# A change to a kernel

A Trainium2 kernel in raw Bass. Each change is traced through the code before it is run; then its result is given, and at the end why.

## The inputs

From the reference program:

~~~python
kernel_name = 'mk_gps_d1_gnn_r8_3b8bc5'
~~~

The reference program's inputs, by name, type and shape:

~~~text
x: float32 [1250, 512]
src: int32 [20000]
dst: int32 [20000]
edge_type_2: int32 [20000]
L0_gnn_basis1: float32 [30, 512, 512]
L0_gnn_att1: float32 [2, 30]
L0_gnn_gate_w1: float32 [2, 512, 1]
L0_gnn_root1: float32 [512, 512]
L0_gnn_bias1: float32 [512]
L0_gnn_basis2: float32 [30, 512, 512]
L0_gnn_att2: float32 [2, 30]
L0_gnn_gate_w2: float32 [2, 512, 1]
L0_gnn_root2: float32 [512, 512]
L0_gnn_bias2: float32 [512]
L0_mix_ln1_g: float32 [2, 512]
L0_mix_ln1_b: float32 [2, 512]
L0_mix_ln2_g: float32 [2, 512]
L0_mix_ln2_b: float32 [2, 512]
L0_mix_Wq: float32 [2, 512, 512]
L0_mix_bq: float32 [2, 512]
L0_mix_Wk: float32 [2, 512, 512]
L0_mix_bk: float32 [2, 512]
L0_mix_Wv: float32 [2, 512, 512]
L0_mix_bv: float32 [2, 512]
L0_mix_Wo: float32 [2, 512, 512]
L0_mix_bo: float32 [2, 512]
L0_mix_proj: float32 [2, 256, 64]
L0_mix_W1: float32 [2, 512, 2048]
L0_mix_b1: float32 [2, 2048]
L0_mix_W2: float32 [2, 2048, 512]
L0_mix_b2: float32 [2, 512]
L0_ffn_Wq: float32 [512, 1024]
L0_ffn_bq: float32 [1024]
L0_ffn_keys: float32 [8, 2, 256, 64]
L0_ffn_w_down: float32 [65536, 512]
L0_ffn_w_up: float32 [65536, 512]
~~~

## The kernel

This version passes the check below. Parts that the changes do not touch are left out, as marked.

~~~python
import itertools
from contextlib import ExitStack
import concourse.bass as bass
from concourse import mybir
F32 = mybir.dt.float32
I32 = mybir.dt.int32
U32 = mybir.dt.uint32
ALU = mybir.AluOpType
ACT = mybir.ActivationFunctionType
AX = mybir.AxisListType.X
ds = bass.ds
NODES, DIM, EDGES = 1250, 512, 20000
P = 125
TILES = NODES // P
# ... lines 15 to 23 left out
CELLS = RELS * NODES * NODES
# ... lines 25 to 28 left out
PKH, NKEYS, TOPK, HALF = 8, 256, 8, 64
SLOTS = PKH * TOPK
# ... lines 31 to 36 left out
def build(nc, a, out):
    with ExitStack() as ctx:
        def sb(name, shape, dt=F32):
            return ctx.enter_context(nc.sbuf_tensor(name, shape, dt))
        def sem(name):
            return ctx.enter_context(nc.semaphore(name))
# ... lines 43 to 59 left out
        ident = sb("ident", [128, 128])
# ... lines 61 to 70 left out
        qv = sb("qv", [128, 10200])
        stage = sb("stage", [128, 5120])
# ... lines 73 to 76 left out
        mv = sb("mv", [P, TILES, 2])
        rs = sb("rs", [P, 4, TILES])
        small = sb("small", [P, 408])
        psum = [ctx.enter_context(nc.psum_tensor(f"bank{i}", [128, 512], F32)) for i in range(8)]
        def view(region, at, shape, parts=128):
            n = 1
            for s in shape:
                n *= s
            v = region[0:parts, at:at + n]
            if len(shape) == 2:
                v = v.rearrange("p (a b) -> p a b", a=shape[0])
            if len(shape) == 3:
                v = v.rearrange("p (a b c) -> p a b c", a=shape[0], b=shape[1])
            return v
# ... lines 91 to 121 left out
        w2_sb = view(big, 8192, [HC, DIM])
        act_t = view(big, 16384, [HH, PT])
        WREL_B = 5100
        wrel = qv[:, :].rearrange("p (l k) -> p l k", l=2)[:, :, 0:4096].rearrange("p l (r k) -> p l r k", r=2)
        zrel = view(big, 0, [COLT, DIM], P)
        xroot = view(big, 10240, [TILES, DIM], P)
        x1 = view(big, 15360, [TILES, DIM], P)
        wflat = wreg[:, :, :].rearrange("p a b -> p (a b)")
        slabs = [region[0:P, 0:5000].rearrange("p (s c r) -> p s c r", s=2, c=COLT) for region in (wflat, qv)]
        root_sb = wflat[:, 5120:7168].rearrange("p (k n) -> p k n", k=KC)
        gx = view(stage, 0, [2, DIM], P)
        gx_t = view(stage, 1024, [2, 4 * P])
        gate = small[:, 400:404].rearrange("p (j r) -> p j r", j=2)
        keys_t = wflat[:, 4096:6144].rearrange("p (h n) -> p h n", h=PKH)
# ... lines 136 to 142 stand in the diff
        y1_t = view(stage, 512, [KC, P])
        a1_t = view(stage, 1012, [ACTS, P])
        o1 = view(stage, 3024, [DIM], P)
        o1_t = view(stage, 4048, [4 * P])
        ROW = 2 * DIM
# ... lines 148 to 154 stand in the diff
        top_v = view(qv, 3072, [PKH, 2, TOPK], P)
        top_i = qv[0:P, 3200:3328].bitcast(U32).rearrange("p (h s k) -> p h s k", h=PKH, s=2)
        top_f = view(qv, 3328, [PKH, 2, TOPK], P)
        sums = view(qv, 2048, [PKH, TOPK * TOPK], P)
        pick = view(qv, 2560, [PKH, TOPK, TOPK], P)
        best_v = view(qv, 3456, [PKH, TOPK], P)
        best_i = qv[0:P, 3520:3584].bitcast(U32).rearrange("p (h k) -> p h k", h=PKH)
        best_hi = qv[0:P, 3584:3648].bitcast(U32)
        best_lo = qv[0:P, 3648:3712].bitcast(U32)
        hi_f = view(qv, 3712, [PKH * TOPK], P)
        lo_f = view(qv, 3776, [PKH * TOPK], P)
        pick_a = view(qv, 3840, [SLOTS], P)
        pick_b = view(qv, 3904, [SLOTS], P)
        q1_t = view(qv, 3968, [KC, P])
        xrep = view(qv, 4480, [4, DIM])
        slots_of = [qv[:, 512 + SLOTS * n:512 + SLOTS * n + SLOTS].bitcast(I32) for n in range(2)]
        probs_of = [view(qv, 640 + SLOTS * n, [SLOTS]) for n in range(2)]
        inner = view(qv, 768, [SLOTS])
        slot_f = view(qv, 832, [SLOTS], P)
        slot_i = qv[0:P, 3712:3712 + SLOTS].bitcast(I32)
        prob_e = view(qv, 3776, [SLOTS], P)
        prob = view(qv, 896, [PKH, TOPK], P)
        prob_s = view(qv, 960, [PKH], P)
        iota8 = view(qv, 968, [TOPK], P)
        s_xin = sem("x_loaded")
        s_const = sem("constants_made")
        s_edge = sem("edges_loaded")
        s_cell = sem("cells_step")
        s_cellp = sem("cells_transposed")
        s_cellsb = sem("cells_t_copied")
        s_cellw = sem("cells_t_written")
        s_cellb = sem("cells_broadcast")
        s_code = sem("edge_code_made")
        s_idx = sem("edge_index_made")
        s_adjz = sem("adjacency_zeroed")
        s_adj = [sem(f"group_added_{n}") for n in range(2)]
        s_sum = sem("copies_added")
        s_ln = sem("ln0_step")
        s_xnw = sem("xn_written")
        s_att = sem("att_loaded")
        s_h = sem("h_stored_and_loaded")
        s_q = sem("q_stored_and_loaded")
# ... lines 197 to 209 left out
        def rsqrt_steps(dve, s, n, src, c0, w, row=0):
# ... lines 211 to 214 left out
            nc.vector.tensor_scalar(yi, vi, -0.5, MAGIC, ALU.mult, ALU.add).then_inc(s, 1)
            n += 2
            for _ in range(NEWTON):
                yield
                dve.wait_ge(s, n)
                nc.vector.tensor_tensor(t, y, y, ALU.mult).then_inc(s, 1)
                dve.wait_ge(s, n + 1)
                nc.vector.tensor_tensor(t, t, v, ALU.mult).then_inc(s, 1)
                dve.wait_ge(s, n + 2)
                nc.vector.tensor_scalar(t, t, -0.5, 1.5, ALU.mult, ALU.add).then_inc(s, 1)
                dve.wait_ge(s, n + 3)
                nc.vector.tensor_tensor(y, y, t, ALU.mult).then_inc(s, 1)
# ... lines 227 to 234 left out
        def setup_pool():
            nc.gpsimd.memset(ident[:, :], 0.0).then_inc(s_const, 1)
# ... lines 237 to 253 left out
        def adjacency_pool(pool):
# ... lines 255 to 265 left out
            for n in range(SUMS):
                rows = slice(272 * n, min(272 * n + 272, CELLS // 1250))
                nc.gpsimd.dma_start(adj_rows[rows, :], adj_b_rows[rows, :], accum_op=ALU.add, max_dma_last_dim=5000).then_inc(s_sum, 16)
        def setup_sp(sp):
            for rows in ROWS:
                sp.dma_start(h[rows, :, :], tok(a["x"])[rows, :, :]).then_inc(s_xin, 16)
# ... lines 272 to 280 left out
            for rows in ROWS:
                sp.dma_start(tok(xn_d)[rows, :, :], h[rows, :, :]).then_inc(s_xnw, 16)
            sp.wait_ge(s_const, 7)
            for n in range(5):
                for rows, count in zip(ROWS, (112, P - 112)):
                    for zero in (adj_zero, adj_b_zero):
                        sp.dma_start(zero[n][rows, :, :], zbuf[rows, :].unsqueeze(1).to_broadcast([count, 4, CELLS // (20 * P)])).then_inc(s_adjz, 16)
            sp.wait_ge(s_adjz, 5 * 64)
            wo_load_sp(sp, 0)
        def setup_dve(dve):
# ... lines 291 to 296 left out
            nc.vector.tensor_scalar(e_f[:, 2, :], e_f[:, 2, :], 0.0, float(NODES), ALU.not_equal, ALU.mult).then_inc(s_cell, 1)
# ... lines 298 to 300 left out
            for n, row in enumerate((0, 2)):
                nc.vector.tensor_scalar(e_q[:, n, :], e_f[:, row, :], 4195.0, None, ALU.mult).then_inc(s_cell, 1)
            dve.wait_ge(s_cell, 5)
            nc.vector.tensor_scalar(e_q, e_q, 19, None, ALU.logical_shift_right).then_inc(s_cell, 1)
            nc.vector.scalar_tensor_tensor(e_f[:, 0, :], e_f[:, 2, :], float(COLT * P), e_f[:, 0, :], ALU.mult, ALU.add).then_inc(s_cell, 1)
# ... lines 306 to 308 left out
            nc.vector.tensor_tensor(e_f[:, 1, :], e_f[:, 1, :], e_f[:, 2, :], ALU.subtract).then_inc(s_cell, 1)
            dve.wait_ge(s_cell, 9)
            nc.vector.scalar_tensor_tensor(cell, e_f[:, 1, :], float(COLT * P * P - P), e_f[:, 0, :], ALU.mult, ALU.add).then_inc(s_cell, 1)
# ... lines 312 to 315 left out
            for t in range(TILES):
                nc.vector.bn_aggr(mv[:, t, :], st6[:, t, :]).then_inc(s_ln, 1)
# ... lines 318 to 320 left out
            for t in range(TILES):
                nc.vector.tensor_scalar(h[:, t, :], h[:, t, :], mv[:, t, 0:1], rs[:, 0, t:t + 1], ALU.subtract, ALU.mult).then_inc(s_ln, 1)
        def merge_dve(dve, i, first, count):
            dve.wait_ge(s_cellb, 16)
            for n in range(first, first + count):
                part = big[0:P, ds(i * 4096 + P * n, P)]
                nc.vector.scalar_tensor_tensor(part, part, cell[:, ds(i * CHUNK + n, 1)], wmask,
                                               ALU.is_equal, ALU.mult, accum_out=code[:, ds(i * CHUNK + n, 1)]).then_inc(s_code, 1)
        def edge_index_dve(dve, i):
# ... lines 330 to 335 left out
            nc.vector.tensor_tensor(trash[:, some], trash[:, some], cell[:, some], ALU.subtract).then_inc(s_idx, 1)
            dve.wait_ge(s_idx, 4 * i + 2)
            nc.vector.tensor_tensor(trash[:, some], trash[:, some], flag[:, some], ALU.mult).then_inc(s_idx, 1)
            dve.wait_ge(s_idx, 4 * i + 3)
            nc.vector.tensor_tensor(e_idx[:, some], trash[:, some], cell[:, some], ALU.add).then_inc(s_idx, 1)
        def setup_pe(pe):
# ... lines 342 to 344 left out
            nc.tensor.transpose(psum[0][0:GROUPS - 128, 128:128 + P], cell[:, 128:GROUPS], ident[0:P, 0:P]).then_inc(s_cellp, 1)
# ... lines 346 to 351 left out
        m = {name: sem("mix_" + name) for name in ADDS}
        s_comb = sem("bases_added")
        s_comb0 = sem("relation_sums_zeroed")
        s_basis = [sem(f"basis_ring_{n}") for n in range(3)]
        s_half = sem("half_bases_added")
        HRING = 4
        s_hload = [sem(f"half_basis_ring_{n}") for n in range(HRING)]
# ... lines 359 to 398 left out
        def bases_sp(sp, l=0):
# ... lines 400 to 408 left out
        def ln1_dve(dve, l):
# ... lines 410 to 413 left out
            for t in range(TILES):
                nc.vector.bn_aggr(mv[:, t, :], st6[:, t, :]).then_inc(m["stat"], 1)
# ... lines 416 to 418 left out
        def attn1_dve(dve, l):
            dve.wait_ge(m["pjT"], l * ADDS["pjT"] + 1)
            for s in range(2):
                rows = slice(64 * s, 64 * s + 64)
                nc.vector.memset(projbd[rows, FEATS * (1 - s):FEATS * (2 - s)], 0.0).then_inc(m["pjS"], 1)
                nc.vector.tensor_scalar(projbd[rows, FEATS * s:FEATS * s + FEATS], psum[7][rows, 0:FEATS], NORM, None,
                                        ALU.mult).then_inc(m["pjS"], 1)
# ... lines 426 to 492 left out
        def attn1_pe(pe, l):
# ... lines 494 to 535 left out
            def unit(i, n):
# ... lines 537 to 540 left out
                for e in range(2):
                    for s in range(2):
                        rows = slice(64 * s, 64 * s + 64)
# ... lines 544 to 590 left out
        def attn1_act(act, l):
# ... lines 592 to 598 left out
            for i in range(PAIRS + 1):
                for c in range(KC):
# ... lines 601 to 607 left out
                    if i:
                        if l == 1 and i == 3 and c == 0:
                            act.wait_ge(g_sem[1]["st"], 16 * PAIRS)
                        for s in range(2):
                            act.wait_ge(m["kmx"], l * ADDS["kmx"] + (i - 1) * 8 + 2 * c + s + 1)
                            nc.scalar.activation(kdash[:, 2 * (i - 1) + c // 2, :].rearrange("p (u e s m) -> p u e s m", u=2, e=2, s=2)[:, c % 2, :, s, :],
                                                 two(psum[unit_bank(c, s)][0:P, :]), ACT.Copy).then_inc(m["kd"], 1)
                if i + 1 < PAIRS:
                    scale(i + 1)
                if i < PAIRS:
                    act.wait_ge(m["dg_mm"], l * ADDS["dg_mm"] + i + 1)
                    nc.scalar.activation(dgs, psum[0][:, 0:2 * PT], ACT.Copy).then_inc(m["dgc"], 1)
        T_BANKS = (4, 5, 2, 3)
        def attn2_act(act, l):
# ... lines 622 to 629 left out
            for b in (1, 3):
                act.wait_ge(m["ctx_pe"], l * ADDS["ctx_pe"] + b + 1)
                nc.scalar.activation(ctx_t[:, 512 * b:512 * b + 512], psum[b][0:HD + 1, :], ACT.Copy).then_inc(m["cTa"], 1)
# ... lines 633 to 658 left out
        def attn3_dve(dve, l):
            UNITS = KC * attended(l)
            def normalize(T, b):
                dve.wait_ge(m["o_pe"], l * ADDS["o_pe"] + 2 * T + b + 1)
                got = psum[4 + b][0:P, 0:4 * (HD + 1)].rearrange("p (h d) -> p h d", h=4)
                nc.vector.reciprocal(rden[:, T % 2, 4 * b:4 * b + 4].unsqueeze(2), got[:, :, HD:HD + 1]).then_inc(m["rd"], 1)
                dve.wait_ge(m["rd"], l * ADDS["rd"] + 2 * T + b + 1)
                nc.vector.tensor_tensor(o_sb[:, T % 2, 256 * b:256 * b + 256].rearrange("p (h d) -> p h d", h=4), got[:, :, 0:HD],
                                        rden[:, T % 2, 4 * b:4 * b + 4].unsqueeze(2).to_broadcast([P, 4, HD]), ALU.mult).then_inc(m["o"], 1)
# ... lines 668 to 672 left out
            for n in range(UNITS + 10):
                if n < UNITS:
# ... lines 675 to 678 left out
                    nc.vector.scalar_tensor_tensor(qneg[:, n % 4, :], qmax[:, n % 4, :], -1.0, diag[:, T, 0, 2 * c:2 * c + 2],
                                                   ALU.mult, ALU.subtract).then_inc(m["qn"], 1)
# ... lines 681 to 697 left out
                if n >= 13 and n % 4 == 1:
                    T = (n - 13) // 4
                    dve.wait_ge(m["ln2"], l * ADDS["ln2"] + 2 * T + 1)
                    nc.vector.bn_aggr(mv[:, T, :], st6[:, T, :]).then_inc(m["ln2"], 1)
        def attn3_act(act, l):
# ... lines 703 to 705 left out
            for n in range(UNITS + 5):
# ... lines 707 to 713 left out
                if n == 1:
                    if l == 0:
                        act.wait_ge(s_idx, 4 * PAIRS)
                    for b in (1, 3):
                        act.wait_ge(m["cT_pe"], l * ADDS["cT_pe"] + b + 1)
                        to, got = context_out(b)
                        nc.scalar.activation(to, got, ACT.Copy).then_inc(m["ctx"], 1)
                if n >= 8 and n % 4 == 0:
                    T = (n - 8) // 4
                    act.wait_ge(m["oT_pe"], l * ADDS["oT_pe"] + T + 1)
                    nc.scalar.activation(o_t[:, T % 2, :], psum[3][:, 0:4 * P], ACT.Copy).then_inc(m["oT"], 1)
            if l == 0:
                act.wait_ge(m["qd_pe"], UNITS)
                for at in (0, WREL_B):
                    nc.scalar.activation(qv[:, at:at + 4096].rearrange("p (a b) -> p a b", b=128), zeros[:, :].unsqueeze(1).to_broadcast([128, 32, 128]),
                                         ACT.Copy).then_inc(s_comb0, 1)
# ... lines 730 to 803 left out
        def norm2(dve, l, i):
            dve.wait_ge(m["y2_pe"], l * ADDS["y2_pe"] + i * KC + KC)
            for j in range(2):
                nc.vector.tensor_scalar(zst[:, j, :], sq1(h[:, ds(i * 2 + j, 1), :]), sq1(mv[:, ds(i * 2 + j, 1), 0:1]), rs[:, 3, ds(i * 2 + j, 1)],
                                        ALU.subtract, ALU.mult).then_inc(m["z2"], 1)
# ... lines 809 to 815 left out
        def mlp_dve(dve):
# ... lines 817 to 823 left out
            def combine(i, blocks):
                for n in blocks:
                    dve.wait_ge(s_basis[n % BRING], i * (16 * BLOCKS // BRING) + 16 * (n // BRING) + 16)
                    dve.wait_ge(s_comb, i * (2 * BLOCKS) + 2 * n + 2 * BRING)
                    for r in range(RELS):
                        nc.vector.scalar_tensor_tensor(wrel[:, 0, r, :], wreg[:, n % BRING, :], att_b[:, 0, ds(i * BLOCKS + (r * BASES + n), 1)],
                                                       wrel[:, 0, r, :], ALU.mult, ALU.add).then_inc(s_comb, 1)
# ... lines 831 to 886 left out
        def mlp_act(act):
            ffn_scale_act(act, 0, 0)
            with act.Fori(0, PAIRS - 1) as i:
                ffn_gelu_act(act, 0, i)
                ffn_scale_act(act, 0, i + 1)
# ... lines 892 to 898 stand in the diff
        AGG_BANKS = (4, 7)
        b_g = b_v
        xin = view(stage, 2024, [2, DIM], P)
        def gcn_sp(sp, gl):
# ... lines 903 to 910 left out
            if gl == 0:
                sp.wait_ge(s_xnw, 32)
                sp.wait_ge(m["y2_pe"], KC + KC * PAIRS)
                for t in range(2):
                    sp.dma_start(gx[:, t, :], tok(xn_d)[:, t, :]).then_inc(s_gx[t], 16)
# ... lines 916 to 919 left out
            if gl == 0:
                for t in range(2, TILES):
                    sp.wait_ge(g["xT_pe"], t - 1)
                    sp.dma_start(gx[:, t % 2, :], tok(xn_d)[:, t, :]).then_inc(s_gx[t % 2], 16)
            def load_slab(t):
                flat = slabs[gl][:, t % 2, :, :].rearrange("p c r -> p (c r)")
                for rows in ROWS:
                    sp.dma_start(flat[rows, :], adj_t[t, rows, :]).then_inc(s_slab[gl][t % 2], 16)
# ... lines 928 to 949 left out
        def gcn_turn_pe(pe, gl, t):
            g = g_sem[gl]
            if gl == 0:
                pe.wait_ge(s_gx[t % 2], 16 * (t // 2) + 16)
# ... lines 954 to 957 left out
            for k in range(KC):
                rows = gx[:, t % 2, 128 * k:128 * k + 128] if gl == 0 else x1[:, t, 128 * k:128 * k + 128]
# ... lines 960 to 1006 left out
        def gcn_act(act, gl):
            g = g_sem[gl]
            def turned(t):
                act.wait_ge(g["xT_pe"], t + 1)
                nc.scalar.activation(gx_t[:, t % 2, :], psum[t % 2][:, 0:4 * P], ACT.Copy).then_inc(g["xT"], 1)
# ... lines 1012 to 1031 left out
        def half_bases_dve(dve, first, count):
            for n in range(first, first + count):
# ... lines 1034 to 1037 left out
                for r in range(RELS):
                    to = wrel[:, 1, r, at:at + 1024]
                    nc.vector.scalar_tensor_tensor(to, half_ring[n % HRING], att_b[:, 1, r * BASES + n // 2:r * BASES + n // 2 + 1], to,
                                                   ALU.mult, ALU.add).then_inc(s_half, 1)
# ... lines 1042 to 1064 left out
        p_w, p_keys, p_keysT, p_keysS, p_res, p_h, p_ln, p_x, p_xT_pe, p_xT, p_q_pe, p_q, p_s_pe, p_top, p_exp, p_slots, p_dot, p_diag, p_up, p_out = (
            sem("mem_" + n) for n in ("weights keys keysT_pe keys_placed residual_in h ln x xT_pe xT q_pe q s_pe top exp slots dots_done "
                                      "weights_placed rows_added taken").split())
        f_z, f_y_pe, f_y, f_f1_pe, f_f1, f_f2_pe, f_h = (sem("ffn1_" + n) for n in "z y_pe y f1_pe f1 f2_pe h".split())
        late_from = {name: ADDS[name] + held + PRE * count for name, held, count in (
# ... lines 1070 to 1077 stand in the diff
        QB = 4
        LN3 = 2 + RSQ
        LN4 = 2 + RSQ
# ... lines 1081 to 1087 stand in the diff
        QUERY_AT = [4 + hh - hh // 2 for hh in range(PKH)]
        SCORE_AT = [10 + 4 * hh for hh in range(PKH)]
        SEARCH_AT = SCORE_AT[0] + 1
# ... lines 1091 to 1097 stand in the diff
        LATE_DVE = [2, 5, 8, 10, 11, 16, 22, 22, 23, 24, 25, 25, 26, 26] + [61, 61, 62, 62, 63, 63, 63, 63, 63]
        LATE_ACT = [2, 4, 5, 7, 8, 10, 11, 13, 18, 28] + [0] * HC
        def landed(t, s):
            return 16 * ((t * SLOTS + s) // RING + 1)
        def column(s):
            return SLOTS // 4 * (s % 4) + s // 4
        def place(t, s):
            return (t * SLOTS + s) % RING
        def h_of(T):
            return h[:, T % HBUFS, :]
        def pieces():
            out = [("f1", n) for n in range(3)]
            for k in range(HC):
                out.append(("f2", k))
                if k + 3 < HC:
                    out.append(("f1", k + 3))
# ... lines 1114 to 1119 stand in the diff
                    for e in range(4):
                        sp.dma_start(to[WIDE * e:WIDE * e + count, 16 * g:16 * g + 16],
                                     what[WIDE * g:WIDE * g + count, 16 * e:16 * e + 16]).then_inc(done, 16)
            def slots_spread(t):
                sp.wait_ge(p_found, 2 * t + 1)
# ... lines 1125 to 1127 left out
                sp.wait_ge(p_found, 2 * t + 2)
                if t:
                    sp.wait_ge(p_probs, SPREAD * t)
                spread(probs_of[t % 2], prob_e, p_probs)
# ... lines 1132 to 1139 left out
            sp.wait_ge(g_sem[1]["st"], 16 * PAIRS)
            sp.dma_start(res_p, tok(res_d)[:, 0, :]).then_inc(p_res, 16)
            sp.wait_ge(s_q, 16 * (TILES - PRE))
            sp.dma_start(q1_t.rearrange("p c n -> p (c n)"), q_d[PRE]).then_inc(s_q, 16)
# ... lines 1144 to 1149 stand in the diff
                    sp.wait_ge(p_h, t + 2)
                    sp.dma_start(res_p, tok(res_d)[:, t + 2, :]).then_inc(p_res, 16)
                if t:
                    sp.wait_ge(p_out, t)
                    sp.dma_start(tok(out)[:, t - 1, :], acc).then_inc(s_out, 16)
                    if t + 3 < TILES:
                        sp.wait_ge(s_h, 16 * t)
                        sp.dma_start(h_of(t + 3), tok(h_d)[:, t + 3, :]).then_inc(s_h, 16)
                if t + 3 < TILES:
                    sp.wait_ge(m["qd_pe"], late_from["qd_pe"] + KC * (t + 1))
                    sp.wait_ge(s_q, 16 * (TILES - PRE) + 16 * (t + 1))
# ... lines 1161 to 1166 stand in the diff
        def mem_pool(pool):
            pool.wait_ge(m["hat"], ATTENDED)
            pool.wait_ge(s_h, 16)
            for t in range(TILES):
                pool.wait_ge(p_slots, SPREAD * (t + 1))
                for s in range(SLOTS):
                    if t * SLOTS + s >= RING:
                        pool.wait_ge(p_up, t * SLOTS + s - RING + 1)
# ... lines 1175 to 1177 left out
        def mem_pe(pe):
# ... lines 1179 to 1181 left out
            def keys_turn():
                pe.wait_ge(p_keys, 16 * 2 * PKH)
                pe.wait_ge(f_f1, HC)
                for u in range(2 * PKH):
                    mm = nc.tensor.transpose(psum[KEY_BANKS[u // 4]][:, 128 * (u % 4):128 * (u % 4) + 128], keys_st[:, u, :], ident[:, :])
                mm.then_inc(p_keysT, 1)
                pe.wait_ge(p_keysS, 4)
                pe.wait_ge(p_w, 32)
            def front(t):
                pe.wait_ge(p_x, t + 1)
# ... lines 1192 to 1198 stand in the diff
                for hh in range(PKH):
                    if hh == QB and gelus[0]:
                        pe.wait_ge(f_f1, gelus[0])
                    for k in range(KC):
# ... lines 1203 to 1206 left out
                    yield
                asked[0] = PKH * (t + 1)
                for hh in range(PKH):
                    pe.wait_ge(p_q, t * PKH + hh + 1)
# ... lines 1211 to 1217 stand in the diff
                    mm.then_inc(p_s_pe, 1)
                    yield
            def attend(T):
                k4 = KC * (T - PRE)
# ... lines 1222 to 1228 left out
                def turn(u):
# ... lines 1230 to 1234 left out
                    for q in range(4):
                        mm = nc.tensor.transpose(psum[2][:, P * q:P * q + P], qfeat[:, u % 2, 128 * q:128 * q + 128], ident[0:P, 0:P])
# ... lines 1237 to 1316 left out
            def row(t, s):
# ... lines 1318 to 1320 left out
                nc.tensor.matmul(psum[7][WIDE * g:WIDE * g + WIDE, :], wsel[:, s % DRING, :], ring[place(t, s)][:, DIM:ROW], start=(s < 4), stop=(s >= SLOTS - 4),
                                 skip_group_check=True).then_inc(p_up, 1)
            def late(n):
                if n >= 0 and n % 4 == 3:
# ... lines 1325 to 1341 stand in the diff
            second = mlp(1)
            for _ in range(8):
                next(second)
            ahead = front(0)
            for _ in range(1 + PKH):
                next(ahead)
            for _ in range(PKH):
                next(ahead)
                for _ in range(3):
# ... lines 1351 to 1369 stand in the diff
                        next(later, None)
                    late(t * SLOTS + s - LAG)
                for _ in ahead:
                    pass
                for _ in later:
                    pass
            for n in range(LAG):
                late(TILES * SLOTS - LAG + n)
        def mem_act(act):
            def attend(T):
# ... lines 1380 to 1395 left out
                nc.scalar.activation(o1_t, psum[2][:, 0:4 * P], ACT.Copy).then_inc(m["oT"], 1)
# ... lines 1397 to 1407 left out
            def turned(t):
                act.wait_ge(p_xT_pe, t + 1)
                nc.scalar.activation(xl_t, psum[0][:, 0:4 * P], ACT.Copy).then_inc(p_xT, 1)
            def biased(t, b):
                act.wait_ge(p_q_pe, 2 * t + b + 1)
                for hh in range(QB * b, QB * b + QB):
                    nc.scalar.activation(pq_t[:, hh, :], psum[b][:, P * (hh % QB):P * (hh % QB) + P], ACT.Identity,
                                         bias=c_bqf[:, hh:hh + 1]).then_inc(p_q, 1)
            def exps(t):
# ... lines 1417 to 1427 stand in the diff
                    act.wait_ge(p_up, t * SLOTS + s - DRING + 1)
                nc.scalar.activation(wsel[:, s % DRING, :], mask, ACT.Relu, scale=inner[:, s:s + 1]).then_inc(p_diag, 1)
            act.wait_ge(s_const, CONSTS)
            for _ in mlp(0):
                pass
            act.wait_ge(p_keysT, 1)
            act.wait_ge(p_w, 32)
            for b in range(4):
                nc.scalar.activation(keys_t[:, 2 * b:2 * b + 2, :], psum[KEY_BANKS[b]][:, :].rearrange("p (h m) -> p h m", h=2), ACT.Copy).then_inc(p_keysS, 1)
            second = mlp(1)
            for _ in range(1 + 5):
                next(second)
            turned(0)
            biased(0, 0)
            biased(0, 1)
            for _ in second:
# ... lines 1444 to 1459 stand in the diff
                        if s == QUERY_AT[QB - 1] + 1:
                            biased(t + 1, 0)
                        if s == QUERY_AT[PKH - 1] + 1:
# ... lines 1463 to 1465 left out
                    for _ in range(LATE_ACT.count(s)):
                        next(later, None)
                for _ in later:
                    pass
        TOPN = 4 * PKH + 2 + 2 * PKH + 4 + 6 + 1 + 2
        def top(dve, t):
            n = t * TOPN
            for hh in range(PKH):
                dve.wait_ge(p_s_pe, t * PKH + hh + 1)
                for s in range(2):
                    nc.vector.max(top_v[:, hh, s, :], psum[3 + s][0:P, 0:NKEYS]).then_inc(p_top, 1)
                n += 2
                yield
                for s in range(2):
                    dve.wait_ge(p_top, n)
                    nc.vector.max_index(top_i[:, hh, s, :], top_v[:, hh, s, :], psum[3 + s][0:P, 0:NKEYS]).then_inc(p_top, 1)
                    yield
                n += 2
            dve.wait_ge(p_top, n)
            nc.vector.tensor_copy(top_f, top_i).then_inc(p_top, 1)
            nc.vector.tensor_tensor(sums.rearrange("p h (i j) -> p h i j", i=TOPK), top_v[:, :, 0, :].unsqueeze(3).to_broadcast([P, PKH, TOPK, TOPK]),
                                    top_v[:, :, 1, :].unsqueeze(2).to_broadcast([P, PKH, TOPK, TOPK]), ALU.add).then_inc(p_top, 1)
            n += 2
            yield
            for hh in range(PKH):
                dve.wait_ge(p_top, n)
                nc.vector.max(best_v[:, hh, :], sums[:, hh, :]).then_inc(p_top, 1)
# ... lines 1493 to 1495 left out
            dve.wait_ge(p_top, n)
            nc.vector.tensor_tensor(prob, best_v, best_v[:, :, 0:1].to_broadcast([P, PKH, TOPK]), ALU.subtract).then_inc(p_exp, 1)
            for hh in range(PKH):
                nc.vector.max_index(best_i[:, hh, :], best_v[:, hh, :], sums[:, hh, :]).then_inc(p_top, 1)
# ... lines 1500 to 1503 left out
            dve.wait_ge(p_top, n)
            nc.vector.tensor_scalar(best_hi, bi, 3, None, ALU.logical_shift_right).then_inc(p_top, 1)
            nc.vector.tensor_scalar(best_lo, bi, 7, None, ALU.bitwise_and).then_inc(p_top, 1)
            n += 2
            dve.wait_ge(p_top, n)
            nc.vector.tensor_copy(hi_f, best_hi).then_inc(p_top, 1)
            nc.vector.tensor_copy(lo_f, best_lo).then_inc(p_top, 1)
            n += 2
            yield
            for s, (where, got) in enumerate(((hi_f, pick_a), (lo_f, pick_b))):
                dve.wait_ge(p_top, n)
                nc.vector.tensor_tensor(pick.rearrange("p h k j -> p (h k) j"), where.unsqueeze(2).to_broadcast([P, SLOTS, TOPK]),
                                        iota8.unsqueeze(1).to_broadcast([P, SLOTS, TOPK]), ALU.is_equal).then_inc(p_top, 1)
                yield
                dve.wait_ge(p_top, n + 1)
                nc.vector.tensor_tensor(pick, pick, top_f[:, :, s, :].unsqueeze(2).to_broadcast([P, PKH, TOPK, TOPK]), ALU.mult).then_inc(p_top, 1)
                yield
                dve.wait_ge(p_top, n + 2)
                nc.vector.tensor_reduce(got, pick.rearrange("p h k j -> p (h k) j"), AX, ALU.add).then_inc(p_top, 1)
                n += 3
                yield
            dve.wait_ge(p_top, n)
            nc.vector.scalar_tensor_tensor(slot_f, pick_a, float(NKEYS), pick_b, ALU.mult, ALU.add).then_inc(p_top, 1)
            n += 1
            dve.wait_ge(p_top, n)
            nc.vector.tensor_copy(slot_i.rearrange("p (e s) -> p s e", e=4), slot_f.rearrange("p (s e) -> p s e", e=4)).then_inc(p_found, 1)
            yield
            dve.wait_ge(p_exp, 2 * t + 2)
            nc.vector.tensor_reduce(prob_s, prob, AX, ALU.add).then_inc(p_top, 1)
            dve.wait_ge(p_top, n + 1)
            nc.vector.reciprocal(prob_s, prob_s).then_inc(p_top, 1)
            dve.wait_ge(p_top, n + 2)
            nc.vector.tensor_tensor(prob_e.rearrange("p (e h k) -> p h k e", e=4, h=PKH), prob.rearrange("p h (k e) -> p h k e", e=4),
                                    prob_s.unsqueeze(2).unsqueeze(3).to_broadcast([P, PKH, TOPK // 4, 4]), ALU.mult).then_inc(p_found, 1)
            yield
        def mem_dve(dve):
            dve.wait_ge(m["hat"], ATTENDED)
            ln2_dve(dve, 1)
            def normed(T):
                if T:
                    dve.wait_ge(f_y_pe, T)
                nc.vector.tensor_scalar(z1, h_of(T), mv[:, T, 0:1], rs[:, 3, T:T + 1], ALU.subtract, ALU.mult).then_inc(f_z, 1)
            def attend(T):
                k = T - PRE
                def shifts(u):
# ... lines 1549 to 1552 left out
                    nc.vector.scalar_tensor_tensor(qneg[:, u, :], qmax[:, u, :], -1.0, diag[:, T, 0, 2 * u:2 * u + 2],
                                                   ALU.mult, ALU.subtract).then_inc(m["qn"], 1)
                def normalize(b):
                    dve.wait_ge(m["o_pe"], late_from["o_pe"] + 2 * k + b + 1)
                    got = psum[5][0:P, 0:4 * (HD + 1)].rearrange("p (h d) -> p h d", h=4)
                    nc.vector.reciprocal(rden[:, b, 0:4].unsqueeze(2), got[:, :, HD:HD + 1]).then_inc(m["rd"], 1)
                    dve.wait_ge(m["rd"], late_from["rd"] + 2 * k + b + 1)
                    nc.vector.tensor_tensor(o1[:, 256 * b:256 * b + 256].rearrange("p (h d) -> p h d", h=4), got[:, :, 0:HD],
                                            rden[:, b, 0:4].unsqueeze(2).to_broadcast([P, 4, HD]), ALU.mult).then_inc(m["o"], 1)
# ... lines 1562 to 1573 left out
                nc.vector.tensor_tensor(h_of(T), psum[6][0:P, :], h_of(T), ALU.add).then_inc(m["hat"], 1)
                yield
                dve.wait_ge(m["hat"], late_from["hat"] + 2 * k + 1)
                nc.vector.tensor_tensor(h_of(T), h_of(T), b_o, ALU.add).then_inc(m["hat"], 1)
                yield
                dve.wait_ge(m["hat"], late_from["hat"] + 2 * k + 2)
                nc.vector.bn_stats(st6[:, T, :], h_of(T)).then_inc(m["ln2"], 1)
                yield
                dve.wait_ge(m["ln2"], late_from["ln2"] + k * LN4 + 1)
                nc.vector.bn_aggr(mv[:, T, :], st6[:, T, :]).then_inc(m["ln2"], 1)
# ... lines 1584 to 1590 left out
            def finish(T):
                dve.wait_ge(f_f2_pe, T + 1)
                nc.vector.tensor_tensor(h_of(T), psum[5][0:P, :], h_of(T), ALU.add).then_inc(f_h, 1)
                yield
                dve.wait_ge(f_h, 2 * T + 1)
                nc.vector.tensor_tensor(h_of(T), h_of(T), b_2, ALU.add).then_inc(f_h, 1)
# ... lines 1597 to 1599 left out
                nc.vector.tensor_tensor(h_of(T), h_of(T), res_p, ALU.add).then_inc(p_h, 1)
                yield
                dve.wait_ge(p_h, T + 1)
                nc.vector.bn_stats(st6[:, T, :], h_of(T)).then_inc(p_ln, 1)
                yield
                dve.wait_ge(p_ln, T * LN3 + 1)
                nc.vector.bn_aggr(mv[:, T, :], st6[:, T, :]).then_inc(p_ln, 1)
                dve.wait_ge(p_ln, T * LN3 + 2)
                for _ in rsqrt_steps(dve, p_ln, T * LN3 + 2, mv[:, T:T + 1, 1], T, 1):
                    yield
# ... lines 1610 to 1625 stand in the diff
                if t:
                    dve.wait_ge(s_out, 16 * t)
                dve.wait_ge(p_up, (t + 1) * SLOTS)
                nc.vector.tensor_tensor(acc, psum[7][0:P, :], h_of(t), ALU.add).then_inc(p_out, 1)
# ... lines 1630 to 1640 stand in the diff
            normed(1)
            for _ in finish(0):
                pass
            dve.wait_ge(p_sel, SELS)
            norm3(0)
            for _ in top(dve, 0):
                pass
            for _ in finish(1):
                pass
            for t in range(TILES):
                ahead = top(dve, t + 1) if t + 1 < TILES else iter(())
                later = itertools.chain(attend(t + PRE), finish(t + PRE)) if t + PRE < TILES else iter(())
                for s in range(SLOTS):
# ... lines 1654 to 1658 left out
                    if SEARCH_AT <= s < TAIL_AT and (s - SEARCH_AT) % 4 < 3:
                        next(ahead, None)
                    if s >= TAIL_AT:
# ... lines 1662 to 1671 left out
        def _(sp):
# ... lines 1673 to 1682 left out
        def _(pool):
# ... lines 1684 to 1688 left out
        def _(pe):
# ... lines 1690 to 1700 left out
        def _(act):
# ... lines 1702 to 1713 left out
        def _(dve):
# ... lines 1715 to 1740 left out
~~~

## The check

Each version is built for the chip and then run in the instruction-level simulator with its race detector on. The run must end, and the outputs must be finite and agree with the reference within bounds. A version can fail by a data race, a semaphore race, a deadlock, NaN or inf, wrong values, a read of memory that it has not written, or a refusal by the build. The simulator fills memory that was never written with NaN and refuses most reads of bytes that still belong to an earlier tile.

## Change 1, to the kernel above

~~~diff
--- before.py
+++ after.py
@@ -136,7 +136,6 @@
         wqf = wflat[:, 0:4096].rearrange("p (k n) -> p k n", k=KC)
         WIDE = 32
         wsel = view(stage, 3536, [DRING, WIDE])
-        selx = view(stage, 4548, [4, 128], P)
         mask = stage[:, 3792:3792 + WIDE]
         res_p = view(stage, 1512, [DIM], P)
         z1 = view(stage, 0, [DIM], P)
@@ -148,7 +147,8 @@
         hflat = h_all[:, :, :].rearrange("p t d -> p (t d)")
         ring = [region[0:128, at + ROW * n:at + ROW * n + ROW] for region, at, count in ((qv, 6528, 3), (big, 17408, 3), (ring_more, 0, 3))
                 for n in range(count)] + [hflat[:, HBUFS * DIM + ROW * n:HBUFS * DIM + ROW * n + ROW] for n in range(3)]
-        xl = view(qv, 0, [DIM], P)
+        xl_of = [view(qv, 0, [DIM], P), view(qv, 9600, [DIM], P)]
+        xl_rows = [view(qv, 0, [DIM]), view(qv, 9600, [DIM])]
         acc = view(qv, 1024, [DIM], P)
         xl_t = view(qv, 1536, [4 * P])
         pq_t = view(qv, 2048, [PKH, P])
@@ -892,7 +892,7 @@
             ffn_gelu_act(act, 0, PAIRS - 1)
         g_names = "w b xT_pe xT gt_pe gt z_pe z r agg out xin st".split()
         g_sem = [{n: sem(f"gcn{gl}_{n}") for n in g_names[0:13 if gl else 11]} for gl in range(2)]
-        s_gx = [sem(f"gcn0_x_{j}") for j in range(2)]
+        s_gx = [sem(f"x_rows_{j}") for j in range(2)]
         s_slab = [[sem(f"gcn{gl}_slab_{j}") for j in range(2)] for gl in range(2)]
         COMB_DONE = 2 * BRING + 2 * BASES
         HALVES_DONE = 4 * BASES
@@ -1070,8 +1070,10 @@
             ("qd_pe", 0, KC), ("qm", 0, KC), ("qn", 0, KC), ("qx", 4, KC), ("qT_pe", 4, KC), ("qT", 2, KC), ("o_pe", 0, 2), ("rd", 0, 2),
             ("o", 2, 2), ("oT_pe", 0, 1), ("oT", 1, 1), ("at_pe", 0, 1), ("hat", 2, 2), ("ln2", RSQ + TOPK, 2))}
         s_row = [sem(f"mem_row_{n}") for n in range(RING)]
-        p_sel, p_found, p_probs, p_xr_pe, p_xr = (
-            sem("mem_" + n) for n in "selectors found probabilities_spread x_spread_pe x_spread".split())
+        p_sel, p_found, p_probs = (
+            sem("mem_" + n) for n in "selectors found probabilities_spread".split())
+        s_xrep = s_gx + [sem(f"x_rows_{g}") for g in (2, 3)]
+        XREP_FROM = (16 * (TILES // 2), 16 * (TILES // 2), 0, 0)
         s_out = sem("out_stored")
         keys_st = view(qv, 5592, [2 * PKH, 128])
         KEY_BANKS = (2, 3, 4, 6)
@@ -1081,7 +1083,7 @@
         F_BANKS = (2, 1)
         ATTENDED = late_from["hat"]
         LAG = 1
-        SELS = 6
+        SELS = 7
         SPREAD = 16 * 16
         X_AT = 1
         TURN_AT = 3
@@ -1091,7 +1093,6 @@
         TAIL_AT = SEARCH_AT + 4 * PKH - 1
         EXP_AT = TAIL_AT + 6
         TAKE_AT = 1
-        SPREAD_AT = [TAIL_AT + 14, TAIL_AT + 15]
         FEAT_AT = [3 * u for u in range(KC)]
         MLP_AT = 28
         LATE_PE = [0, 3, 3, 5, 6, 6, 8, 9, 9, 11, 12, 14, 17, 19, 20, 27] + [MLP_AT + n for n in range(2 * HC)]
@@ -1114,6 +1115,15 @@
             return out
         LATE_ACT[10:] = [MLP_AT + n + 1 for n, what in enumerate(pieces()) if what[0] == "f1"]
         def mem_sp(sp):
+            def x_spread(t):
+                sp.wait_ge(p_x, t + 1)
+                for g in range(4):
+                    if t:
+                        sp.wait_ge(p_dot, t * SLOTS - 3 + g)
+                    else:
+                        sp.wait_ge(p_keysT, 1)
+                    for e in range(4):
+                        sp.dma_start(xrep[WIDE * e:WIDE * e + WIDE, g, :], xl_rows[t % 2][WIDE * g:WIDE * g + WIDE, :]).then_inc(s_xrep[g], 16)
             def spread(to, what, done):
                 for g in range(4):
                     count = min(WIDE, P - WIDE * g)
@@ -1144,6 +1154,7 @@
             sp.wait_ge(p_h, 1)
             sp.dma_start(res_p, tok(res_d)[:, 1, :]).then_inc(p_res, 16)
             sp.wait_ge(s_h, 16)
+            x_spread(0)
             slots_spread(0)
             for t in range(TILES):
                 if t + 2 < TILES:
@@ -1161,6 +1172,7 @@
                     sp.dma_start(q1_t.rearrange("p c n -> p (c n)"), q_d[t + 3]).then_inc(s_q, 16)
                 if t + 1 < TILES:
                     slots_spread(t + 1)
+                    x_spread(t + 1)
             sp.wait_ge(p_out, TILES)
             sp.dma_start(tok(out)[:, TILES - 1, :], acc).then_inc(s_out, 16)
             sp.wait_ge(s_out, 16 * TILES)
@@ -1192,7 +1204,7 @@
                 if asked[0]:
                     pe.wait_ge(p_q, asked[0])
                 for k in range(KC):
-                    mm = nc.tensor.transpose(psum[0][:, P * k:P * k + P], xl[:, 128 * k:128 * k + 128], ident[0:P, 0:P])
+                    mm = nc.tensor.transpose(psum[0][:, P * k:P * k + P], xl_of[t % 2][:, 128 * k:128 * k + 128], ident[0:P, 0:P])
                 mm.then_inc(p_xT_pe, 1)
                 yield
                 pe.wait_ge(p_xT, t + 1)
@@ -1211,7 +1223,7 @@
                     if hh:
                         pe.wait_ge(p_top, t * TOPN + 4 * hh)
                     elif t:
-                        pe.wait_ge(p_xr, 4 * t)
+                        pe.wait_ge(p_top, (t - 1) * TOPN + 4 * PKH)
                     for s in range(2):
                         rows = slice(64 * s, 64 * s + 64)
                         mm = nc.tensor.matmul(psum[3 + s][0:P, 0:NKEYS], pq_t[rows, hh, :], keys_t[rows, hh, :], start=True, stop=True)
@@ -1325,17 +1337,6 @@
                     pe.wait_ge(p_diag, n + 1)
                     for s in range(4):
                         row(n // SLOTS, n % SLOTS - 3 + s)
-            def spread_x(t, g):
-                if g >= 2:
-                    pe.wait_ge(p_xr, 4 * t + g - 1)
-                nc.tensor.matmul(psum[3 + g % 2][:, :], selx[:, g, :], xl, start=True, stop=True).then_inc(p_xr_pe, 1)
-            def behind(t):
-                pe.wait_ge(p_top, t * TOPN + 4 * PKH)
-                pe.wait_ge(p_x, t + 1)
-                spread_x(t, 0)
-                yield
-                spread_x(t, 1)
-                yield
             for _ in mlp(0):
                 pass
             keys_turn()
@@ -1351,19 +1352,10 @@
                     next(second, None)
             for _ in second:
                 pass
-            pe.wait_ge(p_sel, SELS)
-            for _ in behind(0):
-                pass
             for t in range(TILES):
                 ahead = front(t + 1) if t + 1 < TILES else iter(())
-                found = behind(t + 1) if t + 1 < TILES else iter(())
                 later = itertools.chain(attend(t + PRE), mlp(t + PRE)) if t + PRE < TILES else iter(())
                 for s in range(SLOTS):
-                    if s == 0:
-                        spread_x(t, 2)
-                        spread_x(t, 3)
-                    for _ in range(SPREAD_AT.count(s)):
-                        next(found, None)
                     for _ in range((s == TURN_AT) + QUERY_AT.count(s) + SCORE_AT.count(s)):
                         next(ahead, None)
                     for _ in range(LATE_PE.count(s)):
@@ -1417,11 +1409,6 @@
                 act.wait_ge(p_exp, 2 * t + 1)
                 flat = prob.rearrange("p h k -> p (h k)")
                 nc.scalar.activation(flat, flat, ACT.Exp).then_inc(p_exp, 1)
-            def spread_x(t, g):
-                act.wait_ge(p_xr_pe, 4 * t + g + 1)
-                if t:
-                    act.wait_ge(p_dot, t * SLOTS - 3 + g)
-                nc.scalar.activation(xrep[:, g, :], psum[3 + g % 2][:, :], ACT.Copy).then_inc(p_xr, 1)
             def diag(t, s):
                 act.wait_ge(p_dot, t * SLOTS + s + 1)
                 if t * SLOTS + s >= DRING:
@@ -1444,16 +1431,10 @@
                 pass
             exps(0)
             act.wait_ge(p_sel, SELS)
-            spread_x(0, 0)
-            spread_x(0, 1)
             for t in range(TILES):
                 later = itertools.chain(attend(t + PRE), mlp(t + PRE)) if t + PRE < TILES else iter(())
-                spread_x(t, 2)
-                spread_x(t, 3)
                 for s in range(SLOTS):
                     diag(t, s)
-                    if t + 1 < TILES and s in (60, 61):
-                        spread_x(t + 1, s - 60)
                     if t + 1 < TILES:
                         if s == TURN_AT:
                             turned(t + 1)
@@ -1610,16 +1591,14 @@
                 dve.wait_ge(p_ln, T * LN3 + LN3)
                 yield
             def norm3(t):
-                if t:
-                    dve.wait_ge(p_xr_pe, 4 * t)
-                nc.vector.tensor_scalar(xl, h_of(t), mv[:, t, 0:1], rs[:, 0, t:t + 1], ALU.subtract, ALU.mult).then_inc(p_x, 1)
+                nc.vector.tensor_scalar(xl_of[t % 2], h_of(t), mv[:, t, 0:1], rs[:, 0, t:t + 1], ALU.subtract, ALU.mult).then_inc(p_x, 1)
             def dot(t, s):
                 dve.wait_ge(s_row[place(t, s)], landed(t, s))
                 if s == 0:
                     dve.wait_ge(p_slots, SPREAD * (t + 1))
                     dve.wait_ge(p_probs, SPREAD * (t + 1))
                 if s < 4:
-                    dve.wait_ge(p_xr, 4 * t + s + 1)
+                    dve.wait_ge(s_xrep[s], XREP_FROM[s] + 64 * (t + 1))
                 nc.vector.scalar_tensor_tensor(ring[place(t, s)][:, 0:DIM], ring[place(t, s)][:, 0:DIM], probs_of[t % 2][:, column(s):column(s) + 1], xrep[:, s % 4, :],
                                                ALU.mult, ALU.mult, accum_out=inner[:, s:s + 1]).then_inc(p_dot, 1)
             def take(t):
@@ -1630,11 +1609,11 @@
             dve.wait_ge(s_q, 16 * (TILES - PRE))
             for n in range(TOPK):
                 nc.vector.memset(iota8[:, n:n + 1], float(n)).then_inc(m["ln2"], 1)
+            for rows in xl_rows:
+                nc.vector.memset(rows[96:128, :], 0.0).then_inc(p_sel, 1)
             for n in range(2):
                 nc.vector.memset(slots_of[n], 0).then_inc(p_sel, 1)
                 nc.vector.memset(probs_of[n], 0.0).then_inc(p_sel, 1)
-            nc.vector.tensor_copy(selx.rearrange("p g (e m) -> p g e m", e=4),
-                                  ident[0:P, :].rearrange("p (g m) -> p g m", g=4).unsqueeze(2).to_broadcast([P, 4, 4, WIDE])).then_inc(p_sel, 1)
             nc.vector.tensor_reduce(mask, ident[:, :].rearrange("p (g m) -> p m g", g=4), AX, ALU.add).then_inc(p_sel, 1)
             dve.wait_ge(m["ln2"], ADDS["ln2"] + 2 * PRE + RSQ + TOPK)
             normed(0)
~~~

### Trace

1. Hunks in order.
 - `selx` (stage 4548..5060) is dropped.
 - `xl` becomes `xl_of` (rows 0:125) and `xl_rows` (rows 0:128), at qv 0 and qv 9600.
 - `s_gx` is renamed.
 - `p_xr_pe` and `p_xr` go. `s_xrep` is `s_gx` plus two new semaphores, with base `XREP_FROM`.
 - `SELS` goes 6 to 7, and `SPREAD_AT` goes.
 - SP gains `x_spread`, called for tile 0 and for t+1.
 - PE transposes from `xl_of[t % 2]`. The score at hh=0 waits on `p_top` instead of `p_xr`. `spread_x`, `behind` and the `p_sel` wait go.
 - ACT loses `spread_x`.
 - DVE: `norm3` loses its wait, `dot` waits on `s_xrep`, two memsets are added and the selx copy is removed.

2. Space and overlap. qv has 10200 columns. Its ring rows occupy 6528 + 3*1024 = 9600, and the new buffer is 9600..10112, inside the region. `wrel` ends at 5100+4096 = 9196, `slabs[1]` at 5000, `keys_st` at 5592+2048 = 7640. No printed view touches 9600..10112. Some views are in omitted lines and are not guessed at.

3. Do the pad rows get initialised? `xl_rows[0|1][96:128]` are 32 partitions starting at 96, a plain fp32 VectorE memset in SBUF. `norm3` then writes rows 0..124, which overlaps rows 96..124. The DVE executes `dve.wait_ge(p_sel, SELS)` before `norm3(0)`. Increments: 2 (rows) + 4 (slots, probs) + 1 (mask) = 7 = SELS, so both memsets are complete. The Trainium skill says that same-engine waits are often required, and this is a same-engine dependency on VectorE, covered by that wait. Rows 125..127 hold zeros.

4. Could the memset of qv 0..512 hit live slab or relation data? The neighbouring memset of `slots_of` at 512..640 lies in the same slab slot (0..2500) and the same `wrel` relation (0..2048). Those structures are read whole per turn by PE, and layer 1 has finished before `m["hat"]` reaches ATTENDED, which `mem_dve` waits for first. The q stores are covered by the `s_q` wait. Closed as far as the printed lines show.

5. Mapping. The old selector gave output row 32e+m of group g the token 32g+m. The new DMA writes `xrep[WIDE*e:+32, g, :]` from `xl_rows[t%2][WIDE*g:+32, :]`: the same tokens, 32 rows on each side, 512 floats each. For g=3, m=29..31 the old matmul gave zero, and the memset gives zero. Both sides are SBUF fp32 with no cast, legal on the SP queue.

6. Is xrep free for its first write? xrep is 4480..6528, so groups 2 and 3 (5504..6528) overlap `keys_st` from 5592. `x_spread(0)` waits `p_keysT` 1, raised by the last of the 16 transposes. The Trainium skill states that matmuls complete in program order, so all key reads are over. q1_t ends at 3968+500 = 4468, below 4480.

7. Is xrep free for later writes? The last dot of tile t-1 on group g is s=60+g, which brings `p_dot` to (t-1)*64+61+g = t*64-3+g, exactly the wait. For t=1: 61, 62, 63, 64. For t=9: 573..576.

8. Semaphore values on `s_xrep`. The GCN loads for 10 tiles give 5*16 = 80 on each `s_gx`, which equals `XREP_FROM`; PE's last wait there is 16*4+16 = 80. The first x_spread follows `p_x`, far after those waits. Each tile adds 4*16 = 64: the waits are 144 for t=0 and 720 for t=9 on groups 0 and 1, 64 and 640 on groups 2 and 3. Can increments of t+1 fill a wait of t? Group g of t+1 is issued only after dot(t,60+g), which the DVE runs after dot(t,g) has met its wait. No mixing, and each wait is for the full count of all four DMAs.

9. Is `xl_of[t%2]` safe without the old wait in `norm3`? norm3(t+2) rewrites it, issued for the next tile while tile t+1's dots run. The exact line is omitted, but its old `p_xr_pe` wait of 4*(t+1) for norm3(t+1) was met by PE in tile t, at s=0. By then dots (t,0..3) have waited for all sixteen DMAs of tile t, whose completion implies the reads are over. PE's transposes of tile t precede its scores, and DVE has passed `p_s_pe` for them in `top(dve, t)`. Closed on both readers.

10. PSUM banks 3 and 4. Without the spread their last reader before score (t,0) is max_index of hh=7 in tile t-1. `top` adds 4 per head, so after eight heads p_top is (t-1)*TOPN+32, matching `(t - 1) * TOPN + 4 * PKH`. For t=0 the banks were last read by ACT's key copies, and `keys_turn` waits `p_keysS` 4. No same-bank collision.

11. Removed waits may have ordered something else. `dot(t,0)` used to wait on ACT's copy, issued after diag(t-1,60), which also protected `inner[:, 0]`, read by diag(t-1,0) as `scale`. What orders it now? dot(t,s) waits `s_row`; that gather waited `p_up >= t*64+s-RING+1`, with RING = 3+3+3+3 = 12. The row matmul of index t*64+s-12 waits for its `p_diag`, and ACT is strict FIFO, so diag(t-1,s), index t*64+s-64, is done. Example t=1, s=0: p_up ≥ 53, covering index 0. Closed.

12. `pq_t` (2048..3048) shares bytes with `sums` and `pick`. biased(t+1) follows diag(t,s), which waits p_dot of tile t. The DVE issued those dots after the whole of top(t). Unaffected by the removals. PE's lost `p_sel` wait served only `selx`, and ACT still waits before using `mask`.

13. Can SP block a loop? x_spread(0) needs norm3(0), which comes before top(0), so slots_spread(0) follows in order. For x_spread(t+1), SP holds until dot(t,63). Does DVE in tile t need SP work placed later? The res_p load for t+2, the store of t-1, the h load and the q load are all earlier in SP iteration t. slots_spread(t+1) is also earlier, so Pool's gathers are not held. take(t) in tile t+1 needs `s_out` 16*t, the store from iteration t. The res load for t+3 comes after x_spread(t+1) and is needed only by finish(t+3) in tile t+1. p_x for t+1 comes from norm3 inside tile t. The last call is x_spread(9), at t=8, needing p_dot 576. No cycle.

14. Counts elsewhere: semaphores are two removed, two added. PE's `next(ahead)` yields are unchanged by dropping `behind`.

15. Weighing. No fault is found. The riskiest access is `norm3` rewriting an xl buffer that SP DMAs read; `dve.wait_ge(s_xrep[s], XREP_FROM[s] + 64 * (t + 1))` closes it, and the hidden WAR on `inner` is closed by the ring's `p_up` chain. What remains is an unseen user of qv 9600..10112 or 4480..5592. The forecast is a pass.

Verdict before the run: it passes the check (chance of passing: 86 in 100).

### Result

The version passed the check. It also gave the right result on a Trainium2 chip.

## Why change 1 passed

A near version failed with a data race:

~~~text
RaceCondition: Single-core race (core 0)
WRITE(qv) without proper synchronization with prior op READ(qv) which is PE instruction #2895, but this WRITE is only synchronized with PE instructions through #2894. The current op is SDMA packets on HWDGE queue of SP (qSPDynamicHW) engines 0,1,2,3,4,5,6,7,8,9,10,11,12,13,14,15 (#183 on engine 0).
Prior Instruction I-7799 :  PE Matmult wait:S[ffn1_f1]>=16 out=[dt.float32@bank2_set:[[512, 128], [1, 128]]] in=[dt.float32@ident_set:[[128, 128], [1, 128]], dt.float32@qv_set+5592:[[10200, 128], [1, 128]]] start_tensor_calc=True stop_tensor_calc=True is_transpose=True tile_size=(128, 128) tile_position=(0, 0) 
[cut]
~~~

From that version to this one:

~~~diff
--- before.py
+++ after.py
@@ -1121,4 +1121,6 @@
                     if t:
                         sp.wait_ge(p_dot, t * SLOTS - 3 + g)
+                    else:
+                        sp.wait_ge(p_keysT, 1)
                     for e in range(4):
                         sp.dma_start(xrep[WIDE * e:WIDE * e + WIDE, g, :], xl_rows[t % 2][WIDE * g:WIDE * g + WIDE, :]).then_inc(s_xrep[g], 16)
~~~

The easiest break was the first write of `xrep`. It starts at qv 4480 and ends at 6528, while `keys_st` starts at 5592, so group 2 (5504..6016) and group 3 (6016..6528) land on bytes that the 16 key transposes read. `sp.wait_ge(p_x, t + 1)` does not cover those reads: `norm3(0)` follows `finish(0)`, whose PE wait is `f_f2_pe`, raised by `mlp(0)`, and PE runs `keys_turn()` only after that.

The near version lacked `sp.wait_ge(p_keysT, 1)`. Its message names an SP-queue DMA write of qv against PE #2895, a transpose reading `qv_set+5592` into bank2 after `ffn1_f1`>=16. That is the first transpose of `keys_turn`. The write was ordered only through #2894, likely the end of `mlp(0)`; group 2 is likely the writer. `mm.then_inc(p_keysT, 1)` sits on the last transpose, and by the Trainium skill's TensorE page matmuls complete in program order, so the added wait covers all 16.

In the earlier kernel ACT wrote `xrep`, after its own `act.wait_ge(p_keysT, 1)`. Moving the write to SP dropped that cover. The deciding rule comes from the code and the message. Later tiles are held by `sp.wait_ge(p_dot, t * SLOTS - 3 + g)`.

The trace in hindsight. Step 6 decided it: it found the overlap of groups 2 and 3 with `keys_st` and closed it with `p_keysT`, the very wait the near version lacked. Recounted: 7 increments for `SELS`, waits 61..64 and 573..576, `s_xrep` 144 and 720 or 64 and 640, and `RING` 12 all hold. Steps 2, 4 and 9 rest partly on left-out lines (other users of qv, the layer-1 reads, the place of `norm3(t+1)`), and so does the `norm3` part of step 13. The result settles the doubt about unseen users of 9600..10112 and 4480..5592 for the simulator; the chip run gave the right result too.

To carry over. When a buffer's writer moves from one engine's queue to another, list the waits the old queue had already passed before its first write, and check each against earlier readers of every region that shares those bytes.
